# A change to a kernel

A Trainium2 kernel in raw Bass. Each change is traced through the code before it is run; then its result is given, and at the end why.

## The inputs

From the reference program:

~~~python
kernel_name = 'mk_seq_preln_d1_jaxref_r8_28c167'
~~~

The reference program's inputs, by name, type and shape:

~~~text
L0_attn_hidden_states: float32 [4, 1024, 256]
L0_attn_in_proj_w: float32 [768, 256]
L0_attn_dt_proj_w: float32 [256, 128]
L0_attn_dt_proj_b: float32 [256]
L0_attn_A_log: float32 [256, 32]
L0_attn_D_param: float32 [256]
L0_attn_out_proj_w: float32 [256, 256]
L0_attn_gate_w: float32 [704, 256]
L0_attn_up_w: float32 [704, 256]
L0_attn_down_w: float32 [256, 704]
L0_attn_norm1_w: float32 [256]
L0_attn_norm2_w: float32 [256]
L0_ffn_W1: float32 [1024, 256]
L0_ffn_W2: float32 [256, 1024]
L0_ffn_W3: float32 [1024, 256]
~~~

## The kernel

This version passes the check below. Parts that the changes do not touch are left out, as marked.

~~~python
from contextlib import ExitStack
import concourse.bass as bass
from concourse import mybir
F32 = mybir.dt.float32
F32R = mybir.dt.float32r
ALU = mybir.AluOpType
ACT = mybir.ActivationFunctionType
P = 128
D = 256
KD = D // P
SEQ = 1024
T = 512
SUB = T // P
TILES = 4 * SEQ // T
NS = 32
GH = 4
UH = 32
U = 2 * UH
FF = 704
GB = 5
H = 1024
HB = H // P
# ... lines 23 to 63 stand in the diff
    for u in range(U + 8):
        starts.append(starts[-1] + rate - SUM_COST * (u % 4 == 2))
    at, s, slots, ends = starts[FIRST_SLOT], FIRST_SLOT, {}, {}
    for q, (stage, k, n, c) in enumerate(PLAN):
        if (stage, k) in AFTER:
# ... lines 69 to 83 left out
STEPS, ENDS = next(placed for placed in (place_steps(r / 100) for r in range(120, 300)) if placed)
BANK = {step[:2]: q % RING for q, step in enumerate(PLAN)}
def build(nc, x, in_w, dt_w, dt_b, a_log, d_par, out_w, gu_w, down_w, n1, n2, w1, w3, w2, ident, pick, ysel, had, out):
    with ExitStack() as ctx:
        def sb(name, shape, dt=F32):
            return ctx.enter_context(nc.sbuf_tensor(name, shape, dt))
        def bank(name):
            return ctx.enter_context(nc.psum_tensor(name, [P, T], F32))
        def sem(name):
            return ctx.enter_context(nc.semaphore(name))
# ... lines 94 to 104 left out
        an_s = sb("an_s", [P, U])
        par_s = sb("par_s", [P, 8])
        half_s = sb("half_s", [P, 8])
        one_s = sb("one_s", [P, 2])
        kdt = sb("kdt", [P, 2, 2, T], F32R)
        b_s = sb("b_s", [P, 2, T])
        c_s = sb("c_s", [P, 2, T])
        xr_s = sb("xr_s", [P, 2, 2, T])
        zs_s = sb("zs_s", [P, 2, T])
        bt_s = sb("bt_s", [P, RUN * 4, T])
        h_s = sb("h_s", [P, 8, T])
        carry = sb("carry", [P, U])
        tok = sb("tok", [P, SUB, D])
        uT_s = sb("uT_s", [P, 2, KD, T])
# ... lines 119 to 130 stand in the diff
        had_s = th_s[:, 0, 0:P]
        hd_s = sb("hd_s", [P, HB, T])
        bn = sb("bn", [P, 3, SUB, 6])
        mv = sb("mv", [P, 2, SUB, 2])
        ve = sb("ve", [P, 3, 8])
        rs = sb("rs", [P, 3, 8])
# ... lines 137 to 144 stand in the diff
        l_x, l_xo, l_xrep, l_out = sem("l_x"), sem("l_xo"), sem("l_xrep"), sem("l_out")
        l_rows = sem("l_rows")
        l_dx = [sem(f"l_dx{k}") for k in range(4)]
        l_k = [sem(f"l_k{h}") for h in range(2)]
        l_b = [sem(f"l_b{h}") for h in range(2)]
        w_in, w_gu, w_out, w_an, w_zero, w_pick, w_had, w_w2, w_w2c = (
            sem(f"w_{n}") for n in ("in", "gu", "out", "an", "zero", "pick", "had", "w2", "w2c"))
        pe_dt, pe_y = sem("pe_dt"), sem("pe_y")
        mm = {s: sem(f"mm_{s}") for s in ("uT", "dtr", "xb", "dtp", "z", "c0", "c1", "out", "hT", "gate", "up", "down",
                                         "xT",
                                         "w1", "w3", "w2")}
# ... lines 156 to 172 stand in the diff
        def rows(dram, t):
            return dram[bass.ds(t * T, T), :].rearrange("(s p) d -> p s d", p=P)
        def bodies(eng, body):
# ... lines 176 to 182 stand in the diff
            body(LAST, 1, False, True, True)
            body(LAST + 1, 0, False, False, True)
        def known(i):
            return isinstance(i, int)
        def from_tile(i, least):
            return not known(i) or i >= least
        block = ctx.enter_context(nc.Block())
        @block.sync
        def _(sp):
# ... lines 192 to 204 left out
            def load_run(t, par, r):
# ... lines 206 to 213 left out
                if r >= 4 or from_tile(t, 1):
                    sp.wait_ge(v_sc, scanned)
                for g in range(GH):
                    src = dx_rows[par, h].rearrange("(a b g) t -> g b a t", a=4, g=GH)[g, p]
                    sp.dma_start(bt_s[NS * g:NS * g + NS, slot:slot + 4, :], src.partition_broadcast(NS))\
# ... lines 219 to 225 stand in the diff
                sp.wait_ge(v_dtl, made_dt)
                if from_tile(t, 1):
                    sp.wait_ge(pe_dt, spread_dt)
# ... lines 229 to 235 stand in the diff
                    by_pool = number((t - 1) * len(POOL_PAIRS) + made(POOL_PAIRS, 16 * h + 15))
                    tiles = number(t)
                    sp.wait_ge(v_bt, by_dve)
                    if POOL_PAIRS:
                        sp.wait_ge(g_bt, by_pool)
                    sp.wait_ge(a_b[h], tiles)
# ... lines 242 to 244 left out
            def body(i, par, pre, units, post):
                nt = i + 1
                if known(i) and i == -1:
                    sp.dma_start(had_s, had).then_inc(l_w["d"], 16)
                    sp.dma_start(hd_s[:, 0:4, :].rearrange("p a (b d) -> p (a b) d", d=D), w2).then_inc(l_w["d"], 16)
                    sp.dma_start(out_s[:, :, :], out_w).then_inc(l_w["e"], 16)
                    sp.dma_start(gu_s[:, :, :, :], gu_w).then_inc(l_w["e"], 16)
                    sp.dma_start(down_s[:, 0:GB, :], down_w[:, 0:GB, :]).then_inc(l_w["e"], 16)
                    sp.dma_start(down_s[0:64, GB, :], down_w[0:64, GB, :]).then_inc(l_w["e"], 16)
# ... lines 254 to 268 stand in the diff
                            for h in range(2):
# ... lines 270 to 287 stand in the diff
            bodies(sp, body)
# ... lines 289 to 295 stand in the diff
                     "w2": (v_o, 2)}
            def done(stage, k, tile):
                s, per = freed[stage]
                k = {"dtp1": 1}.get(stage, k)
# ... lines 300 to 320 left out
            def spread(i, u):
                h, p = u // UH, unit_channel(u)
                n = i * U + u
# ... lines 324 to 337 stand in the diff
                    last = nc.tensor.matmul(p_y[32 * j:32 * j + 32, :], ysel_s[:, 28 - 4 * row:60 - 4 * row],
                                            h_s[:, u % 8, :], start=(m % 8 == 0), stop=(m % 8 == 7))
                last.then_inc(pe_y, 1)
            def dense(q, j, i, par, on):
# ... lines 342 to 346 left out
                if stage in ("uT", "hT", "xT"):
# ... lines 348 to 350 left out
                    ins = nc.tensor.transpose(ps[:, P * j:P * j + P], tok[:, j, P * k:P * k + P], ident_s[:, :])
# ... lines 352 to 377 left out
                elif stage in ("w1", "w3"):
                    pe.wait_ge(a_xT, t * 2 + j + 1)
                    ins = nc.tensor.matmul(ps[:, :], (w1_s if stage == "w1" else w3_s)[:, j, P * k:P * k + P],
                                           nT[:, j, :], start=(j == 0), stop=(j == 1))
                else:
# ... lines 383 to 385 left out
                    ins = nc.tensor.matmul(ps[:, D * (j // 8):D * (j // 8) + D], hd_s[:, f, P * s:P * s + P],
                                           w2_s[:, f, :], start=(f == 0), stop=(f == HB - 1))
                if j == n - 1:
                    ins.then_inc(mm[stage[:3] if stage[:3] == "dtp" else stage], 1)
# ... lines 390 to 396 stand in the diff
            def body(i, par, pre, units, post):
# ... lines 398 to 404 stand in the diff
                    if known(i) and i == 0 and u == 0:
                        pe.wait_ge(w_w2c, 4)
                        pe.wait_ge(w_out, 3)
# ... lines 408 to 422 left out
        def _(act):
# ... lines 424 to 433 left out
            def scale_weights():
# ... lines 435 to 438 left out
                for k in range(KD):
                    A(gu_s[:, k, :, :], gu_s[:, k, :, :], ACT.Copy, scale=par_s[:, 2 + k:3 + k]).then_inc(w_gu, 1)
            def keep_w2():
                for k in range(4):
                    act.wait_ge(w_w2, k + 1)
                    src = (ring[k] if k < RING else p_y)[:, :].rearrange("p (b d) -> p b d", d=D)
                    A(w2_s[:, 2 * k:2 * k + 2, :], src, ACT.Copy).then_inc(w_w2c, 1)
# ... lines 446 to 452 stand in the diff
                        ins = A(dst[:, s, :], src[:, s, :], ACT.Copy, scale=scale[:, s:s + 1])
                    else:
# ... lines 455 to 493 stand in the diff
                    if units:
                        for k in range(2):
                            if u == ENDS["z", k] + 1:
                                act.wait_ge(mm["z"], i * 2 + k + 1)
                                if from_tile(i, 1):
                                    act.wait_ge(mm["out"], i * 2)
                                A(zs_s[:, k, :], ring[BANK["z", k]][:, :], ACT.Tanh, scale=0.5).then_inc(a_zt, 1)
                        if u == ENDS["c1", 0] + 1:
                            act.wait_ge(mm["c1"], i + 1)
# ... lines 503 to 515 stand in the diff
                        for k in range(2):
                            if u == ENDS["uT", k] + 1:
                                act.wait_ge(mm["uT"], nt * 2 + k + 1)
                                if from_tile(i, 1):
                                    act.wait_ge(mm["z"], i * 2)
# ... lines 521 to 526 left out
                        if u == ENDS["dtr", 0] + 1:
# ... lines 528 to 530 left out
                            A(dtr_s[:, :], ring[BANK["dtr", 0]][:, :], ACT.Copy).then_inc(a_dtr, 1)
                        if u == ENDS["xb", 0] + 1:
                            act.wait_ge(mm["xb"], nt + 1)
                            if from_tile(nt, 1):
                                act.wait_ge(l_xrep, nt * 128)
# ... lines 536 to 566 stand in the diff
                                if from_tile(pt, 1):
                                    act.wait_ge(mm["w3"], pt * HB)
                                A(nT[:, k, :], ring[BANK["hT", k]][:, :], ACT.Copy).then_inc(a_hT, 1)
                            if u == ENDS["xT", k] + 1:
                                act.wait_ge(mm["xT"], pt * 2 + k + 1)
# ... lines 572 to 574 left out
                        for f in range(GB + 1):
                            if u == ENDS["gate", f] + 1:
                                act.wait_ge(mm["gate"], pt * (GB + 1) + f + 1)
                                if f >= 2:
                                    act.wait_ge(v_mh, pt * (GB + 1) + f - 1)
                                elif from_tile(pt, 1):
                                    act.wait_ge(v_hd, pt * HB)
# ... lines 582 to 591 stand in the diff
                                if f >= 2:
                                    act.wait_ge(v_hd, pt * HB + f - 1)
                                else:
# ... lines 595 to 600 stand in the diff
            V = nc.vector
            V.memset(half_s[:, :], -0.5).then_inc(w_zero, 1)
            V.memset(one_s[:, :], 1.0).then_inc(w_zero, 1)
# ... lines 604 to 618 left out
            def drive(i, k):
                h, r = k // 16, k // 2
                two = slice(2 * k % 16, 2 * k % 16 + 2)
                if k == [p for p in DVE_PAIRS if p // 16 == h][0]:
# ... lines 623 to 629 stand in the diff
                if u % 2 == 0:
                    if k in POOL_PAIRS:
                        dve.wait_ge(g_bt, i * len(POOL_PAIRS) + made(POOL_PAIRS, k))
                    else:
                        dve.wait_ge(v_bt, i * len(DVE_PAIRS) + made(DVE_PAIRS, k))
                    if par:
# ... lines 636 to 658 stand in the diff
                dve.wait_ge(v_st, t * 4 + 4)
# ... lines 660 to 672 stand in the diff
                    if known(i) and i == -1 and u == ENDS["dtr", 0]:
                        butterflies()
                    if pre and (not known(i) or nt < LAST):
                        if u in (X_SLOT, X_SLOT + 1):
# ... lines 677 to 686 left out
                    if units:
                        for k in range(2):
                            if u == ENDS["z", k] + 2:
                                dve.wait_ge(a_zt, i * 2 + k + 1)
                                V.scalar_tensor_tensor(out=zs_s[:, k, :], in0=zs_s[:, k, :], scalar=1.0,
# ... lines 692 to 726 stand in the diff
                        gate_z(i, par, 0)
                    if post:
                        for k in range(2):
                            two = slice(2 * k, 2 * k + 2)
                            def view(stage):
                                return ring[BANK[stage, k]][:, :].rearrange("p (s d) -> p s d", d=D)
# ... lines 733 to 771 stand in the diff
                            if u == ENDS["gate", f] + 2:
                                dve.wait_ge(a_gt, m + 1)
                                V.scalar_tensor_tensor(out=th_s[0:n, f % 2, :], in0=th_s[0:n, f % 2, :], scalar=1.0,
                                                       in1=ring[BANK["gate", f]][0:n, :], op0=ALU.add, op1=ALU.mult)\
                                    .then_inc(v_ga, 1)
                            if u == (ENDS["up", f] + 2 if f < GB else ENDS["gate", f] + 2):
# ... lines 778 to 783 left out
                                up = ring[BANK["gate", f]][64:P, :] if f == GB else ring[BANK["up", f]][:, :]
# ... lines 785 to 802 left out
            bodies(dve, body)
        @block.gpsimd
        def _(pool):
# ... lines 806 to 814 stand in the diff
                G.tensor_tensor(mb[:, 0, :], nm[:, 0, :], rs[:, 0, :], ALU.mult).then_inc(g_r, 1)
            def drive(i, k):
                h, r = k // 16, k // 2
                two = slice(2 * k % 16, 2 * k % 16 + 2)
# ... lines 819 to 823 left out
            def body(i, par, pre, units, post):
                nt, pt, other = i + 1, i - 1, 1 - par
                for u in range(U):
# ... lines 827 to 829 left out
                    if units and u % 2:
                        h, k = u // UH, u // 2
                        two = slice(u % 8 - 1, u % 8 + 1)
# ... lines 833 to 835 left out
                        if par == 0:
                            G.tensor_tensor(carry[:, u - 1:u + 1], h_s[:, two, T - 1], one_s[:, :], ALU.mult)\
                                .then_inc(g_car, 1)
                            pool.wait_ge(g_car, i * (PAIRS // 2) + k + 1)
                        G.tensor_tensor(h_s[:, two, :], h_s[:, two, :],
                                        c_s[:, h, :].unsqueeze(1).broadcast_to([P, 2, T]), ALU.mult)\
                            .then_inc(g_hc, 1)
                    if pre:
# ... lines 844 to 865 stand in the diff
                                .then_inc(g_r2, 1)
                        for k in range(2):
                            if u == ENDS["out", 1] + 12 + 3 * k:
# ... lines 869 to 878 stand in the diff
                                .then_inc(g_rr2, 1)
                            pool.wait_ge(g_rr2, pt + 1)
                            G.tensor_tensor(mb[:, 1, 0:SUB], nm[:, 1, 0:SUB], rs[:, 2, 0:SUB], ALU.mult)\
# ... lines 882 to 888 stand in the diff
    import numpy as np
    import concourse.bacc as bacc
    from concourse.bass_utils import run_bass_kernel_spmd
# ... lines 892 to 898 left out
    gate, up = arr("attn_gate_w").T, arr("attn_up_w").T
    gu = np.concatenate([w[:, f * P:min(f * P + P, FF)] for f in range(GB + 1) for w in (gate, up)], axis=1)
    down = np.zeros(((GB + 1) * P, D), np.float32)
# ... lines 902 to 904 left out
    scale = 1.0 / (2 * H ** 0.5)
# ... lines 906 to 933 left out
    res = run_bass_kernel_spmd(nc, [arrays], core_ids=[0])
    return res.results[0]["out_0"]
~~~

## The check

Each version is built for the chip and then run in the instruction-level simulator with its race detector on. The run must end, and the outputs must be finite and agree with the reference within bounds. A version can fail by a data race, a semaphore race, a deadlock, NaN or inf, wrong values, a read of memory that it has not written, or a refusal by the build. The simulator fills memory that was never written with NaN and refuses most reads of bytes that still belong to an earlier tile.

## Change 1, to the kernel above

~~~diff
--- before.py
+++ after.py
@@ -23,41 +23,45 @@
 EPS = 1e-5
 LAST = TILES - 1
 PAIRS = U // 2
-POOL_PAIRS = [k for k in range(PAIRS) if k % 8 in (1, 4, 6)]
+POOL_PAIRS = [k for k in range(PAIRS) if k % 8 in (0, 3, 5)]
 DVE_PAIRS = [k for k in range(PAIRS) if k not in POOL_PAIRS]
 RUN = 4
 AHEAD = 3
 LEAD = 3
+B_SLOT = 30
 def made(pairs, k):
     return sum(p <= k for p in pairs)
+DT_BANK = [u % 3 for u in range(U - 1)] + [1]
+DT_GAP = [4, 2] + [3] * (U - 3) + [2]
 def unit_channel(u):
     j = u % UH
     return 8 * (j % 4) + j // 4
 PRE = {"uT", "dtr", "xb", "dtp0", "dtp1", "c0"}
 MID = {"z", "c1"}
-WIDE = 1.8
 PLAN = ([("c1", 0, 2, .86)]
         + [("uT", k, 4, .2) for k in range(2)]
         + [("dtr", 0, 2, .86)]
         + [("out", k, 4, .43) for k in range(2)]
-        + [("z", 0, 2, WIDE)]
-        + [("hT", k, 4, .11) for k in range(2)]
         + [("xb", 0, 2, .86)]
-        + [s for f in range(GB) for s in (("gate", f, 2, .86), ("up", f, 2, .86))
-           + ((("dtp0", 0, 1, .86),) if f == 3 else ())] + [("gate", GB, 2, .86)]
+        + [("z", k, 2, .86) for k in range(2)]
+        + [("hT", k, 4, .2) for k in range(2)]
+        + [s for f in range(GB) for s in (("gate", f, 2, .86), ("up", f, 2, .86))] + [("gate", GB, 2, .86)]
+        + [("dtp0", 0, 1, .86), ("dtp1", 0, 1, .86)]
         + [("down", k, 12, .43) for k in range(2)]
-        + [("z", 1, 2, WIDE)]
-        + [("xT", k, 4, .11) for k in range(2)]
         + [("c0", 0, 2, .86)]
+        + [("xT", k, 4, .2) for k in range(2)]
         + [s for f in range(HB) for s in (("w1", f, 2, .86), ("w3", f, 2, .86))]
-        + [("dtp1", 0, 1, .86)]
         + [("w2", k, 16, .43) for k in range(2)])
-GAP = 4
-AFTER = {("uT", 0): (None, 1), ("out", 0): (None, 3), ("hT", 0): (("out", 1), GAP), ("xT", 0): (("down", 1), GAP)}
+GAP = 5
+AFTER = {("uT", 0): (None, 1), ("out", 0): (None, 3), ("hT", 0): (("out", 1), GAP), ("down", 0): (("gate", GB), 2),
+         ("c0", 0): (("down", 1), 3), ("xT", 0): (("down", 1), GAP)}
 RING = 3
 FIRST_SLOT, LAST_SLOT = 0, 62
 X_SLOT = 58
-XL_SLOT = 4
+XL_SLOT = 54
+XO_SLOT = 44
+KEPT_SLOT = 5
+DT_STEP = 8
 SUM_COST = .9
 def place_steps(rate):
     starts = [0.0]
@@ -119,12 +123,10 @@
         kept = sb("kept", [P, 2, 2, SUB])
         dtr_s = sb("dtr_s", [P, T])
         xb_s = sb("xb_s", [P, T])
-        sp_e = sb("sp_e", [P, T])
-        sp_l = sb("sp_l", [P, T])
-        sp_r = sb("sp_r", [P, T])
-        sp_w = sb("sp_w", [P, T])
-        st_dt = sb("st_dt", [P, 2, T], F32R)
-        res = sb("res", [P, SUB, D])
+        dt_s = sb("dt_s", [P, 2, T])
+        dx_s = sb("dx_s", [P, T])
+        st_dt = sb("st_dt", [P, 2, 2, T], F32R)
+        res = sb("res", [P, 2, SUB, D])
         xo = sb("xo", [P, SUB, D])
         nT = sb("nT", [P, KD, T])
         th_s = sb("th_s", [P, 2, T])
@@ -137,8 +139,8 @@
         nm = sb("nm", [P, 2, 8])
         mb = sb("mb", [P, 2, 8])
         sq = sb("sq", [P, SUB])
-        p_dt = [bank(f"p_dt{k}") for k in range(2)]
-        p_b = [bank(f"p_b{k}") for k in range(2)]
+        p_dt = [bank(f"p_dt{k}") for k in range(3)]
+        p_b = bank("p_b")
         p_y = bank("p_y")
         ring = [bank(f"p_r{k}") for k in range(RING)]
         l_w = {w: sem(f"l_{w}") for w in ("a", "b", "c", "d", "e", "f")}
@@ -156,17 +158,16 @@
         a_dA, a_u, a_uT, a_xl, a_dtr, a_xb = (sem(f"a_{n}") for n in ("dA", "u", "uT", "xl", "dtr", "xb"))
         a_c = [sem(f"a_c{h}") for h in range(2)]
         a_b = [sem(f"a_b{h}") for h in range(2)]
-        a_abs, a_rel, a_e, a_l, a_dth, a_zt = (sem(f"a_{n}") for n in ("abs", "rel", "e", "l", "dth", "zt"))
+        a_sp, a_dt, a_dth, a_zt = (sem(f"a_{n}") for n in ("sp", "dt", "dth", "zt"))
         a_sq, a_hn, a_hT, a_gt, a_xn, a_xT, a_ft = (sem(f"a_{n}") for n in
                                                           ("sq", "hn", "hT", "gt", "xn", "xT", "ft"))
-        v_bt, v_sc, v_st, v_mv, v_ve, v_zs, v_w, v_ln, v_c, v_dtl, v_kept = (
-            sem(f"v_{n}") for n in ("bt", "sc", "st", "mv", "ve", "zs", "w", "ln", "c", "dtl", "kept"))
-        v_yf, v_yz, v_h, v_ms, v_ga, v_mh, v_x1, v_st2, v_mv2, v_ve2 = (
-            sem(f"v_{n}") for n in ("yf", "yz", "h", "ms", "ga", "mh", "x1", "st2", "mv2", "ve2"))
+        a_ve, a_kept, a_ms, a_ve2 = (sem(f"a_{n}") for n in ("ve", "kept", "ms", "ve2"))
+        v_bt, v_sc, v_st, v_mv, v_zs, v_dtl = (sem(f"v_{n}") for n in ("bt", "sc", "st", "mv", "zs", "dtl"))
+        v_yf, v_yz, v_h, v_ga, v_mh, v_x1, v_st2, v_mv2 = (
+            sem(f"v_{n}") for n in ("yf", "yz", "h", "ga", "mh", "x1", "st2", "mv2"))
         v_fa, v_hd, v_o = sem("v_fa"), sem("v_hd"), sem("v_o")
         g_rr, g_rr2, g_car, g_bt = sem("g_rr"), sem("g_rr2"), sem("g_car"), sem("g_bt")
-        g_hc, g_r, g_r2, g_r3, g_s, g_dt, g_dx, g_hx = (sem(f"g_{n}") for n in
-                                                            ("hc", "r", "r2", "r3", "s", "dt", "dx", "hx"))
+        g_hc, g_r, g_r2, g_r3, g_dx, g_hx = (sem(f"g_{n}") for n in ("hc", "r", "r2", "r3", "dx", "hx"))
         dx_rows = nc.dram_tensor("dx_rows", [2, 2, P, T], F32).ap()
         x_t = x.rearrange("b s d -> (b s) d")
         out_t = out.rearrange("b s d -> (b s) d")
@@ -176,7 +177,7 @@
             body(-1, 1, True, False, False)
             body(0, 0, True, True, False)
             body(1, 1, True, True, True)
-            with eng.Fori(1, LAST // 2) as pair:
+            for pair in range(1, LAST // 2):
                 body(pair * 2, 0, True, True, True)
                 body(pair * 2 + 1, 1, True, True, True)
             body(LAST - 1, 0, True, True, True)
@@ -219,7 +220,7 @@
                       .then_inc(l_dx[r % 4], 16)
             def keep_rows(t, par, h):
                 sp.wait_ge(g_dx, t * 2 + h + 1)
-                sp.dma_start(dx_rows[par, h], sp_w[:, :]).then_inc(l_rows, 16)
+                sp.dma_start(dx_rows[par, h], dx_s[:, :]).then_inc(l_rows, 16)
             def load_dt(t, h):
                 made_dt, spread_dt = number(t * 2 + h + 1), number((t - 1) * U + UH * (h + 1))
                 sp.wait_ge(a_dth, made_dt)
@@ -229,7 +230,7 @@
                 for part in range(2):
                     for q in range(2):
                         sp.dma_start(kdt[64 * part:64 * part + 64, h, q, :].bitcast(F32),
-                                     st_dt[64 * q:64 * q + 64, part, :].bitcast(F32)).then_inc(l_k[h], 16)
+                                     st_dt[64 * q:64 * q + 64, h, part, :].bitcast(F32)).then_inc(l_k[h], 16)
             def load_b(t, h):
                 if from_tile(t, 1):
                     by_dve = number((t - 1) * len(DVE_PAIRS) + made(DVE_PAIRS, 16 * h + 15))
@@ -254,15 +255,15 @@
                 if known(i) and i == 0:
                     sp.dma_start(w1_s[:, :, :], w1).then_inc(l_w["f"], 16)
                     sp.dma_start(w3_s[:, :, :], w3).then_inc(l_w["f"], 16)
-                if post:
-                    if from_tile(i - 1, 1):
-                        sp.wait_ge(l_out, (i - 1) * 16)
-                    sp.dma_start(xo[:, :, :], rows(x_t, i - 1)).then_inc(l_xo, 16)
                 for u in range(U):
                     if u % 4 == 0:
                         r = u // 4 + AHEAD
                         if (units if r < 16 else pre):
                             load_run(i + r // 16, par if r < 16 else 1 - par, r % 16)
+                    if units and u == XO_SLOT:
+                        if from_tile(i, 1):
+                            sp.wait_ge(g_hx, i * 2)
+                        sp.dma_start(xo[:, :, :], rows(x_t, i)).then_inc(l_xo, 16)
                     if pre:
                         if u == ENDS["xb", 0] + 2:
                             sp.wait_ge(a_xb, nt + 1)
@@ -270,18 +271,18 @@
                                 for g in range(GH):
                                     sp.dma_start(xr_s[g:P:GH, 1 - par, h, :], xb_s[NS * h:NS * h + NS, :])\
                                       .then_inc(l_xrep, 16)
-                        if u == ENDS["dtp0", 0] + 9:
+                        if u == ENDS["dtp1", 0] + 6:
                             keep_rows(nt, 1 - par, 0)
-                        if u == 32:
+                        if u == max(32, ENDS["dtp1", 0] + DT_STEP):
                             load_dt(nt, 0)
                         if u == 34:
                             load_b(nt, 0)
+                        if u == 42:
+                            keep_rows(nt, 1 - par, 1)
                         if u == 40 and (not known(i) or nt < LAST):
                             if post:
                                 sp.wait_ge(mm["xT"], i * 2)
                             sp.dma_start(tok[:, :, :], rows(x_t, nt + 1)).then_inc(l_x, 16)
-                        if u == ENDS["dtp1", 0] + 9:
-                            keep_rows(nt, 1 - par, 1)
                         if u == 63:
                             load_b(nt, 1)
                             load_dt(nt, 1)
@@ -289,7 +290,7 @@
             sp.wait_ge(l_out, 16 * TILES)
         @block.tensor
         def _(pe):
-            freed = {"uT": (a_uT, 2), "dtr": (a_dtr, 1), "xb": (a_xb, 1), "dtp0": (a_rel, 2), "dtp1": (a_rel, 2),
+            freed = {"uT": (a_uT, 2), "dtr": (a_dtr, 1), "xb": (a_xb, 1), "dtp0": (a_sp, 2), "dtp1": (a_sp, 2),
                      "z": (v_zs, 2), "c0": (a_c[0], 1), "c1": (a_c[1], 1), "out": (v_h, 2), "hT": (a_hT, 2),
                      "gate": (v_ga, GB + 1),
                      "up": (v_mh, GB + 1), "down": (v_x1, 2), "xT": (a_xT, 2), "w1": (v_fa, HB), "w3": (v_hd, HB),
@@ -324,14 +325,14 @@
                 sel = pick_s[:, p % 16, :]
                 if u % UH == 0:
                     pe.wait_ge(l_k[h], (i + 1) * 64)
-                if u >= 2 or from_tile(i, 1):
-                    pe.wait_ge(v_sc, n - 1)
-                nc.tensor.matmul(p_dt[u % 2][:, :], sel, kdt[:, h, p // 16, :], start=True, stop=True)\
+                if u >= 3 or from_tile(i, 1):
+                    pe.wait_ge(v_sc, n - DT_GAP[u] + 1)
+                nc.tensor.matmul(p_dt[DT_BANK[u]][:, :], sel, kdt[:, h, p // 16, :], start=True, stop=True)\
                     .then_inc(pe_dt, 1)
             def sum_states(i, m):
                 pe.wait_ge(g_hc, i * PAIRS + 2 * m + 2)
                 if m % 8 == 0 and (m or from_tile(i, 1)):
-                    pe.wait_ge(v_yf, i * 2 + m // 8)
+                    pe.wait_ge(v_yz, i * 2 + m // 8)
                 for j in range(4):
                     u = 4 * m + j
                     row = unit_channel(u) % 8
@@ -390,7 +391,7 @@
             def transform_w2():
                 pe.wait_ge(w_had, 6)
                 pe.wait_ge(a_c[0], 1)
-                pe.wait_ge(a_rel, 2)
+                pe.wait_ge(a_sp, 2)
                 for k in range(4):
                     ps = ring[k] if k < RING else p_y
                     nc.tensor.matmul(ps[:, :], had_s, hd_s[:, 4 + k, :], start=True, stop=True).then_inc(w_w2, 1)
@@ -398,7 +399,7 @@
                 def on(stage):
                     return pre if stage in PRE else units if stage in MID else post
                 for u in range(U):
-                    if known(i) and i == -1 and u == ENDS["dtp1", 0] + 1:
+                    if known(i) and i == -1 and u == ENDS["c0", 0] + 1:
                         transform_w2()
                     if known(i) and i == 1 and u == 0:
                         pe.wait_ge(l_w["f"], 32)
@@ -446,7 +447,15 @@
             def decay(i, u):
                 act.wait_ge(pe_dt, i * U + u + 1)
                 c = UH * (u // UH) + unit_channel(u)
-                A(p_dt[u % 2][:, :], p_dt[u % 2][:, :], ACT.Exp, scale=an_s[:, c:c + 1]).then_inc(a_dA, 1)
+                A(p_dt[DT_BANK[u]][:, :], p_dt[DT_BANK[u]][:, :], ACT.Exp, scale=an_s[:, c:c + 1]).then_inc(a_dA, 1)
+            def x_spread(t):
+                act.wait_ge(v_mv, t * 4 + 4)
+                if from_tile(t, 1):
+                    act.wait_ge(g_r, t)
+                A(ve[:, 0, 0:SUB], mv[:, 0, :, 1], ACT.Copy, bias=EPS)
+                A(ve[:, 0, SUB:], mv[:, 0, :, 1], ACT.Copy, scale=1.0 + EPS, bias=EPS * EPS)
+                A(nm[:, 0, 0:SUB], mv[:, 0, :, 0], ACT.Copy, scale=-1.0)
+                A(nm[:, 0, SUB:], mv[:, 0, :, 0], ACT.Copy, scale=-1.0).then_inc(a_ve, 1)
             def normalise(dst, src, scale, bias, signal):
                 for s in range(SUB):
                     if bias is None:
@@ -455,39 +464,29 @@
                         ins = A(dst[:, s, :], src[:, s, :], ACT.Identity, scale=scale[:, s:s + 1],
                                 bias=bias[:, s:s + 1])
                 ins.then_inc(signal, 1)
-            def softplus(t, u, h):
-                s0 = ENDS[f"dtp{h}", 0]
-                m = t * 2 + h
+            def softplus(t, u):
+                s0 = ENDS["dtp1", 0]
                 if u == s0 + 1:
-                    act.wait_ge(mm["dtp"], m + 1)
-                    if h or from_tile(t, 1):
-                        act.wait_ge(v_c, m)
-                        act.wait_ge(g_dt, m)
-                    if h and from_tile(t, 1) or from_tile(t, 2):
-                        act.wait_ge(v_yz, m - 2)
-                    v = ring[BANK[f"dtp{h}", 0]][:, :]
-                    A(sp_e[:, :], v, ACT.Abs, bias=par_s[:, 4 + h:5 + h]).then_inc(a_abs, 1)
-                    A(sp_r[:, :], v, ACT.Relu, bias=par_s[:, 4 + h:5 + h]).then_inc(a_rel, 1)
-                    act.wait_ge(a_abs, m + 1)
-                    A(sp_e[:, :], sp_e[:, :], ACT.Exp, scale=-1.0).then_inc(a_e, 1)
-                if u == s0 + 3:
-                    act.wait_ge(v_w, m + 1)
-                    if h or from_tile(t, 1):
-                        act.wait_ge(v_dtl, m)
-                    A(sp_l[:, :], sp_w[:, :], ACT.Ln).then_inc(a_l, 1)
-                if u == s0 + 8:
-                    if h:
-                        act.wait_ge(l_k[0], (t + 1) * 64)
-                    elif from_tile(t, 1):
-                        act.wait_ge(l_k[1], t * 64)
-                    act.wait_ge(g_dt, m + 1)
-                    A(st_dt[:, 0, :], sp_l[:, :], ACT.Copy).then_inc(a_dth, 1)
+                    for h in range(2):
+                        m = t * 2 + h
+                        act.wait_ge(mm["dtp"], m + 1)
+                        if from_tile(t, 1):
+                            act.wait_ge(g_dx, m - 1)
+                            act.wait_ge(v_dtl, m - 1)
+                        A(dt_s[:, h, :], ring[BANK[f"dtp{h}", 0]][:, :], ACT.Softplus, bias=par_s[:, 4 + h:5 + h])\
+                            .then_inc(a_sp, 1)
+                for h in range(2):
+                    if u == s0 + 2 + h:
+                        act.wait_ge(a_sp, t * 2 + h + 1)
+                        if from_tile(t, 1):
+                            act.wait_ge(l_k[h], t * 64)
+                        A(st_dt[:, h, 0, :], dt_s[:, h, :], ACT.Copy).then_inc(a_dth, 1)
             def body(i, par, pre, units, post):
                 nt, pt, other = i + 1, i - 1, 1 - par
                 for u in range(U):
                     if known(i) and i == -1 and u == ENDS["dtp0", 0] + 5:
                         scale_weights()
-                    if known(i) and i == -1 and u == ENDS["dtp1", 0] + 5:
+                    if known(i) and i == -1 and u == ENDS["c0", 0] + 5:
                         keep_w2()
                     if (units if u + 1 < U else pre):
                         decay(i + (u + 1) // U, (u + 1) % U)
@@ -503,13 +502,24 @@
                             if from_tile(i, 1):
                                 act.wait_ge(g_hc, i * PAIRS)
                             A(c_s[:, 1, :], ring[BANK["c1", 0]][:, :], ACT.Copy).then_inc(a_c[1], 1)
-                        if u == 8:
+                        if u == B_SLOT:
                             act.wait_ge(l_b[1], (i + 1) * 64)
-                            A(p_b[1][:, :], b_s[:, 1, :], ACT.Copy).then_inc(a_b[1], 1)
+                            act.wait_ge(v_bt, i * len(DVE_PAIRS) + made(DVE_PAIRS, 15))
+                            A(p_b[:, :], b_s[:, 1, :], ACT.Copy).then_inc(a_b[1], 1)
                     if pre:
-                        if u == 44:
+                        if u == X_SLOT + 3 and (not known(i) or nt < LAST):
+                            x_spread(nt + 1)
+                        if u == KEPT_SLOT:
+                            act.wait_ge(g_r, nt + 1)
+                            if post:
+                                act.wait_ge(a_xl, i)
+                            A(kept[:, other, 0, :], rs[:, 0, 0:SUB], ACT.Copy)
+                            A(kept[:, other, 1, :], mb[:, 0, 0:SUB], ACT.Copy).then_inc(a_kept, 1)
+                        if u == B_SLOT + UH:
                             act.wait_ge(l_b[0], (nt + 1) * 64)
-                            A(p_b[0][:, :], b_s[:, 0, :], ACT.Copy).then_inc(a_b[0], 1)
+                            if units:
+                                act.wait_ge(v_bt, nt * len(DVE_PAIRS))
+                            A(p_b[:, :], b_s[:, 0, :], ACT.Copy).then_inc(a_b[0], 1)
                         if u == 0:
                             act.wait_ge(g_r, nt + 1)
                             normalise(tok, tok, rs[:, 0, SUB:], mb[:, 0, SUB:], a_u)
@@ -536,31 +546,40 @@
                                 act.wait_ge(l_b[0], nt * 64)
                                 act.wait_ge(l_b[1], nt * 64)
                             A(xb_s[:, :], ring[BANK["xb", 0]][:, :], ACT.Copy).then_inc(a_xb, 1)
-                        for h in range(2):
-                            softplus(nt, u, h)
+                        softplus(nt, u)
+                    if units and u == XL_SLOT:
+                        act.wait_ge(l_xo, (i + 1) * 16)
+                        act.wait_ge(a_kept, i + 1)
+                        if from_tile(i, 2):
+                            act.wait_ge(l_out, (i - 1) * 16)
+                        normalise(res[:, par], xo, kept[:, par, 0, :], kept[:, par, 1, :], a_xl)
                     if post:
-                        if u == XL_SLOT:
-                            act.wait_ge(l_xo, (pt + 1) * 16)
-                            act.wait_ge(v_kept, pt + 1)
-                            if from_tile(pt, 1):
-                                act.wait_ge(a_xn, pt)
-                                act.wait_ge(v_o, pt * 2)
-                            normalise(res, xo, kept[:, other, 0, :], kept[:, other, 1, :], a_xl)
                         for k in range(2):
-                            if u == ENDS["out", k] + 1:
+                            if u == ENDS["out", k] + 2:
                                 act.wait_ge(v_h, pt * 2 + k + 1)
                                 if k == 0 and from_tile(pt, 1):
                                     act.wait_ge(v_hd, pt * HB)
                                 for s in (2 * k, 2 * k + 1):
-                                    ins = A(th_s[:, s // 2, D * (s % 2):D * (s % 2) + D], res[:, s, :], ACT.Square,
-                                            accum_out=sq[:, s:s + 1])
+                                    ins = A(th_s[:, s // 2, D * (s % 2):D * (s % 2) + D], res[:, other, s, :],
+                                            ACT.Square, accum_out=sq[:, s:s + 1])
                                 ins.then_inc(a_sq, 1)
                     if post:
-                        if u == ENDS["out", 1] + 3:
+                        if u == ENDS["out", 1] + 2:
+                            act.wait_ge(a_sq, pt * 2 + 2)
+                            if from_tile(pt, 1):
+                                act.wait_ge(g_r2, pt)
+                            A(ve[:, 1, 0:SUB], sq[:, :], ACT.Copy, scale=1.0 / D, bias=EPS).then_inc(a_ms, 1)
+                        if u == ENDS["down", 1] + 2:
+                            act.wait_ge(v_mv2, pt * 4 + 4)
+                            if from_tile(pt, 1):
+                                act.wait_ge(g_r3, pt)
+                            A(ve[:, 2, 0:SUB], mv[:, 1, :, 1], ACT.Copy, bias=EPS)
+                            A(nm[:, 1, 0:SUB], mv[:, 1, :, 0], ACT.Copy, scale=-1.0).then_inc(a_ve2, 1)
+                        if u == ENDS["out", 1] + 4:
                             act.wait_ge(g_r2, pt + 1)
                             if pre:
                                 act.wait_ge(mm["uT"], nt * 2 + 2)
-                            normalise(tok, res, rs[:, 1, :], None, a_hn)
+                            normalise(tok, res[:, other], rs[:, 1, :], None, a_hn)
                         for k in range(2):
                             if u == ENDS["hT", k] + 1:
                                 act.wait_ge(mm["hT"], pt * 2 + k + 1)
@@ -582,10 +601,10 @@
                                 n = 64 if f == GB else P
                                 A(th_s[0:n, f % 2, :], ring[BANK["gate", f]][0:n, :], ACT.Tanh, scale=0.5)\
                                     .then_inc(a_gt, 1)
-                        if u == ENDS["down", 1] + 2:
+                        if u == ENDS["down", 1] + 4:
                             act.wait_ge(g_r3, pt + 1)
                             act.wait_ge(mm["hT"], pt * 2 + 2)
-                            normalise(tok, res, rs[:, 2, :], mb[:, 1, :], a_xn)
+                            normalise(tok, res[:, other], rs[:, 2, :], mb[:, 1, :], a_xn)
                         for f in range(HB):
                             if u == ENDS["w1", f] + 1:
                                 act.wait_ge(mm["w1"], pt * HB + f + 1)
@@ -595,6 +614,7 @@
                                     act.wait_ge(v_mh, (pt + 1) * (GB + 1))
                                 A(th_s[:, f % 2, :], ring[BANK["w1", f]][:, :], ACT.Tanh, scale=0.5)\
                                     .then_inc(a_ft, 1)
+            x_spread(0)
             bodies(act, body)
         @block.vector
         def _(dve):
@@ -623,7 +643,7 @@
                     dve.wait_ge(a_b[h], i + 1)
                 dve.wait_ge(l_dx[r % 4], (i * 4 + r // 4 + 1) * 64)
                 V.tensor_tensor(bt_s[:, two, :], bt_s[:, two, :],
-                                p_b[h][:, :].unsqueeze(1).broadcast_to([P, 2, T]), ALU.mult).then_inc(v_bt, 1)
+                                p_b[:, :].unsqueeze(1).broadcast_to([P, 2, T]), ALU.mult).then_inc(v_bt, 1)
             def scan(i, par, u):
                 n, k = i * U + u, u // 2
                 dve.wait_ge(a_dA, n + 1)
@@ -636,23 +656,22 @@
                         dve.wait_ge(g_car, (i - 1) * (PAIRS // 2) + k + 1)
                 if u >= 8 or from_tile(i, 1):
                     dve.wait_ge(pe_y, i * (U // 4) + u // 4 - 1)
-                V.tensor_tensor_scan(h_s[:, u % 8, :], p_dt[u % 2][:, :], bt_s[:, u % 16, :],
+                V.tensor_tensor_scan(h_s[:, u % 8, :], p_dt[DT_BANK[u]][:, :], bt_s[:, u % 16, :],
                                      carry[:, u:u + 1] if par else 0.0, ALU.mult, ALU.add).then_inc(v_sc, 1)
             def gate_y(t, par, h):
                 m = t * 2 + h
                 dve.wait_ge(pe_y, t * (U // 4) + 8 * h + 8)
-                dve.wait_ge(g_dt, min(m + 3, TILES * 2) if known(t) else m + 3)
-                V.scalar_tensor_tensor(out=sp_r[:, :], in0=xr_s[:, par, h, :], scalar=par_s[:, 6 + h:7 + h],
+                V.scalar_tensor_tensor(out=p_y[:, :], in0=xr_s[:, par, h, :], scalar=par_s[:, 6 + h:7 + h],
                                        in1=p_y[:, :], op0=ALU.mult, op1=ALU.add).then_inc(v_yf, 1)
             def gate_z(t, par, h):
                 dve.wait_ge(v_yf, t * 2 + h + 1)
                 dve.wait_ge(v_zs, t * 2 + h + 1)
-                V.tensor_tensor(zs_s[:, h, :], sp_r[:, :], zs_s[:, h, :], ALU.mult).then_inc(v_yz, 1)
+                V.tensor_tensor(zs_s[:, h, :], p_y[:, :], zs_s[:, h, :], ALU.mult).then_inc(v_yz, 1)
             def x_stats(t, s):
                 if s == 0:
                     dve.wait_ge(l_x, (t + 1) * 16)
                 if from_tile(t, 1):
-                    dve.wait_ge(v_ve, t)
+                    dve.wait_ge(a_ve, t)
                 for k in (s, s + 1):
                     V.bn_stats(bn[:, 0, k, :], tok[:, k, :]).then_inc(v_st, 1)
             def x_moments(t):
@@ -660,13 +679,6 @@
                 V.tensor_copy(nm[:, 1, 4:5], half_s[:, 0:1])
                 for s in range(SUB):
                     V.bn_aggr(mv[:, 0, s, :], bn[:, 0, s, :]).then_inc(v_mv, 1)
-                dve.wait_ge(v_mv, t * 4 + 4)
-                if from_tile(t, 1):
-                    dve.wait_ge(g_r, t)
-                V.tensor_scalar(ve[:, 0, 0:SUB], mv[:, 0, :, 1], EPS, None, ALU.add)
-                V.tensor_scalar(ve[:, 0, SUB:], mv[:, 0, :, 1], 1.0 + EPS, EPS * EPS, ALU.mult, ALU.add)
-                V.tensor_scalar(nm[:, 0, 0:SUB], mv[:, 0, :, 0], -1.0, None, ALU.mult)
-                V.tensor_scalar(nm[:, 0, SUB:], mv[:, 0, :, 0], -1.0, None, ALU.mult).then_inc(v_ve, 1)
             def body(i, par, pre, units, post):
                 nt, pt, other = i + 1, i - 1, 1 - par
                 for u in range(U):
@@ -692,35 +704,14 @@
                                                        in1=ring[BANK["z", k]][:, :], op0=ALU.add, op1=ALU.mult)\
                                     .then_inc(v_zs, 1)
                     if pre:
-                        if u == XL_SLOT + 1:
-                            dve.wait_ge(g_r, nt + 1)
-                            if post:
-                                dve.wait_ge(a_xl, i)
-                            V.tensor_copy(kept[:, other, 0, :], rs[:, 0, 0:SUB])
-                            V.tensor_copy(kept[:, other, 1, :], mb[:, 0, 0:SUB]).then_inc(v_kept, 1)
                         for h in range(2):
-                            s0, m = ENDS[f"dtp{h}", 0], nt * 2 + h
-                            if u == s0 + 2:
-                                dve.wait_ge(a_e, m + 1)
-                                if h or from_tile(nt, 1):
-                                    dve.wait_ge(l_rows, m * 16)
-                                V.tensor_scalar(sp_w[:, :], sp_e[:, :], 1.0, None, ALU.add).then_inc(v_w, 1)
-                            if u == s0 + 4:
-                                dve.wait_ge(a_l, m + 1)
-                                V.scalar_tensor_tensor(out=sp_l[:, :], in0=sp_w[:, :], scalar=-1.0, in1=sp_l[:, :],
-                                                       op0=ALU.add, op1=ALU.min).then_inc(v_ln, 1)
-                            if u == s0 + 5:
-                                dve.wait_ge(v_ln, m + 1)
-                                V.scalar_tensor_tensor(out=sp_w[:, :], in0=sp_w[:, :], scalar=-1.0, in1=sp_e[:, :],
-                                                       op0=ALU.add, op1=ALU.subtract).then_inc(v_c, 1)
-                            if u == s0 + 9:
-                                if h:
-                                    dve.wait_ge(l_k[0], (nt + 1) * 64)
-                                elif from_tile(nt, 1):
-                                    dve.wait_ge(l_k[1], nt * 64)
+                            s0, m = ENDS["dtp1", 0], nt * 2 + h
+                            if u == s0 + 4 + 2 * h:
+                                if from_tile(nt, 1):
+                                    dve.wait_ge(l_k[h], nt * 64)
                                 dve.wait_ge(a_dth, m + 1)
-                                V.tensor_tensor(st_dt[:, 1, :], sp_l[:, :], st_dt[:, 0, :].bitcast(F32), ALU.subtract)\
-                                    .then_inc(v_dtl, 1)
+                                V.tensor_tensor(st_dt[:, h, 1, :], dt_s[:, h, :], st_dt[:, h, 0, :].bitcast(F32),
+                                                ALU.subtract).then_inc(v_dtl, 1)
                     if units and u == 36:
                         gate_y(i, par, 0)
                     if units and u == 37:
@@ -733,39 +724,29 @@
                             if u == ENDS["out", k] + 1:
                                 dve.wait_ge(mm["out"], pt * 2 + k + 1)
                                 dve.wait_ge(a_xl, pt + 1)
-                                V.tensor_tensor(res[:, two, :], view("out"), res[:, two, :], ALU.add)\
+                                V.tensor_tensor(res[:, other, two, :], view("out"), res[:, other, two, :], ALU.add)\
                                     .then_inc(v_h, 1)
                             if u == ENDS["down", k] + 1:
                                 dve.wait_ge(mm["down"], pt * 2 + k + 1)
                                 dve.wait_ge(g_hx, pt * 2 + k + 1)
-                                V.tensor_tensor(res[:, two, :], view("down"), res[:, two, :], ALU.add)\
+                                V.tensor_tensor(res[:, other, two, :], view("down"), res[:, other, two, :], ALU.add)\
                                     .then_inc(v_x1, 1)
                             if u == ENDS["down", k] + 2 - k:
                                 dve.wait_ge(v_x1, pt * 2 + k + 1)
                                 for s in (2 * k, 2 * k + 1):
-                                    V.bn_stats(bn[:, 1, s, :], res[:, s, :]).then_inc(v_st2, 1)
+                                    V.bn_stats(bn[:, 1, s, :], res[:, other, s, :]).then_inc(v_st2, 1)
                                 if k == 1:
                                     dve.wait_ge(v_st2, pt * 4 + 4)
+                                    if from_tile(pt, 1):
+                                        dve.wait_ge(a_ve2, pt)
                                     V.tensor_copy(nm[:, 1, 5:6], half_s[:, 0:1])
                                     for s in range(SUB):
                                         V.bn_aggr(mv[:, 1, s, :], bn[:, 1, s, :]).then_inc(v_mv2, 1)
                             if u == min(ENDS["w2", k] + 2, U - 1):
                                 dve.wait_ge(mm["w2"], pt * 2 + k + 1)
-                                dve.wait_ge(g_hx, pt * 2 + 2)
-                                V.tensor_tensor(xo[:, two, :], view("w2"), res[:, two, :], ALU.add)\
+                                dve.wait_ge(a_xn, pt + 1)
+                                V.tensor_tensor(res[:, other, two, :], view("w2"), res[:, other, two, :], ALU.add)\
                                     .then_inc(v_o, 1)
-                        if u == ENDS["out", 1] + 2:
-                            dve.wait_ge(a_sq, pt * 2 + 2)
-                            if from_tile(pt, 1):
-                                dve.wait_ge(g_r2, pt)
-                            V.tensor_scalar(ve[:, 1, 0:SUB], sq[:, :], 1.0 / D, EPS, ALU.mult, ALU.add)\
-                                .then_inc(v_ms, 1)
-                        if u == ENDS["down", 1] + 1:
-                            dve.wait_ge(v_mv2, pt * 4 + 4)
-                            if from_tile(pt, 1):
-                                dve.wait_ge(g_r3, pt)
-                            V.tensor_scalar(ve[:, 2, 0:SUB], mv[:, 1, :, 1], EPS, None, ALU.add)
-                            V.tensor_scalar(nm[:, 1, 0:SUB], mv[:, 1, :, 0], -1.0, None, ALU.mult).then_inc(v_ve2, 1)
                         for f in range(GB + 1):
                             m = pt * (GB + 1) + f
                             n = 64 if f == GB else P
@@ -806,9 +787,9 @@
             G = nc.gpsimd
             pool.wait_ge(w_zero, 2)
             def x_norm(t):
-                pool.wait_ge(v_ve, t + 1)
+                pool.wait_ge(a_ve, t + 1)
                 if from_tile(t, 1):
-                    pool.wait_ge(v_kept, t)
+                    pool.wait_ge(a_kept, t)
                     pool.wait_ge(a_u, t)
                 G.tensor_tensor(rs[:, 0, :], ve[:, 0, :], half_s[:, :], ALU.pow).then_inc(g_rr, 1)
                 pool.wait_ge(g_rr, t + 1)
@@ -844,22 +825,17 @@
                         if u == X_SLOT + 3 and (not known(i) or nt < LAST):
                             x_norm(nt + 1)
                         for h in range(2):
-                            s0, m = ENDS[f"dtp{h}", 0], nt * 2 + h
-                            if u == s0 + 5:
-                                pool.wait_ge(v_c, m + 1)
-                                G.tensor_tensor(sp_l[:, :], sp_l[:, :], sp_w[:, :], ALU.subtract).then_inc(g_s, 1)
-                            if u == s0 + 6:
-                                pool.wait_ge(a_rel, m + 1)
-                                pool.wait_ge(g_s, m + 1)
-                                G.tensor_tensor(sp_l[:, :], sp_l[:, :], sp_r[:, :], ALU.add).then_inc(g_dt, 1)
-                            if u == s0 + 7:
-                                pool.wait_ge(g_dt, m + 1)
+                            s0, m = ENDS["dtp1", 0], nt * 2 + h
+                            if u == s0 + 4 + 8 * h:
+                                pool.wait_ge(a_sp, m + 1)
                                 pool.wait_ge(l_xrep, (nt + 1) * 128)
-                                G.tensor_tensor(sp_w[:, :], sp_l[:, :], xr_s[:, other, h, :], ALU.mult)\
+                                if h or from_tile(nt, 1):
+                                    pool.wait_ge(l_rows, m * 16)
+                                G.tensor_tensor(dx_s[:, :], dt_s[:, h, :], xr_s[:, other, h, :], ALU.mult)\
                                     .then_inc(g_dx, 1)
                     if post:
                         if u == ENDS["out", 1] + 2:
-                            pool.wait_ge(v_ms, pt + 1)
+                            pool.wait_ge(a_ms, pt + 1)
                             if from_tile(pt, 1):
                                 pool.wait_ge(a_hn, pt)
                             G.tensor_tensor(rs[:, 1, 0:SUB], ve[:, 1, 0:SUB], half_s[:, 0:SUB], ALU.pow)\
@@ -869,10 +845,10 @@
                                 pool.wait_ge(a_hn, pt + 1)
                                 pool.wait_ge(l_xo, (pt + 1) * 16)
                                 two = slice(2 * k, 2 * k + 2)
-                                G.tensor_tensor(res[:, two, :], res[:, two, :], xo[:, two, :], ALU.add)\
+                                G.tensor_tensor(res[:, other, two, :], res[:, other, two, :], xo[:, two, :], ALU.add)\
                                     .then_inc(g_hx, 1)
                         if u == ENDS["down", 1] + 1:
-                            pool.wait_ge(v_ve2, pt + 1)
+                            pool.wait_ge(a_ve2, pt + 1)
                             if from_tile(pt, 1):
                                 pool.wait_ge(a_xn, pt)
                             G.tensor_tensor(rs[:, 2, 0:SUB], ve[:, 2, 0:SUB], half_s[:, 0:SUB], ALU.pow)\
@@ -882,7 +858,7 @@
                                 .then_inc(g_r3, 1)
                 if post:
                     pool.wait_ge(v_o, pt * 2 + 2)
-                    pool.dma_start(rows(out_t, pt), xo[:, :, :]).then_inc(l_out, 16)
+                    pool.dma_start(rows(out_t, pt), res[:, other]).then_inc(l_out, 16)
             x_norm(0)
             bodies(pool, body)
 def kernel(**inputs):
~~~

### Trace

1. The diff, in order.
- Constants: POOL_PAIRS becomes k%8 in (0,3,5); adds B_SLOT, DT_BANK and DT_GAP; reorders PLAN and AFTER; moves XL_SLOT; adds XO, KEPT and DT_STEP.
- SBUF: `sp_*` go; `dt_s` and `dx_s` are new; `st_dt` and `res` double.
- PSUM: `p_dt` 3 banks, `p_b` 1.
- Semaphores: a_sp, a_dt, a_ve, a_kept, a_ms, a_ve2 replace several.
- `Fori` becomes a Python loop.
- SP: dx_s rows, st_dt by h, xo loaded at slot 44, keep_rows moved.
- PE: freed uses a_sp; v_sc wait by DT_GAP; sum_states waits v_yz; transform_w2 moves to c0+1.
- ACT: x_spread, Softplus, p_b copies at 30 and 62, kept, xl at 54, ms and ve2.
- DVE: shared p_b, p_y gated in place, w2 sum into res.
- Pool: only the dx product remains of softplus; output DMA comes from res.

2. Space. PSUM: 3+1+1+3 = 8 banks, all 8. SBUF per partition: `sp_*` 8 KiB removed; dt_s 4, dx_s 2, st_dt +4, res +4 added; net +6 KiB. The visible large buffers sum to about 142 KiB; weights are declared in left-out lines, so the total cannot be formed. Whether the name `dt_s` is already taken there is also unprinted.

3. The loop: TILES=8, LAST=7, range(1,3) gives tiles 2..5, then 6, 7 and body 8. Every tile occurs once. The `known` tests at -1, 0 and 1 do not match the new integers.

4. p_dt rotation. DT_BANK: 0,1,2,…; unit 60→0, 61→1, 62→2, 63→1; next tile 0→0, 1→1, 2→2. DT_GAP has 2+61+1 = 64 entries. Unit 63 waits v_sc ≥ n-1, so scan 61 is complete. Next unit 0 waits n-3: scan 60. Unit 1 waits n-1: scan 63, bank 1's last user. Unit 2 waits for scan 63, though bank 2 was last used by 62; stricter, harmless. In the first tile, units 0..2 meet fresh banks and unit 3 waits v_sc ≥ 1. No bank is written while scanned.

5. Single p_b. Half 1: ACT at slot 30 waits `v_bt >= i*20+made(DVE_PAIRS,15)`. Pool has 12 pairs, DVE 20; pair 15 (15%8=7) is DVE, so all half-0 readers are finished. The first half-1 DVE pair is 17, since 16 is a Pool pair, and it waits a_b[1] ≥ i+1. Half 0 of the next tile: ACT at slot 62 waits v_bt ≥ nt*20, past pair 31. Pair 1 is the first reader and waits a_b[0]. Overwrites are ordered both ways.

6. Can step 5 form a cycle? ACT issues decay(31) before the copy at slot 30; decay(31) needs spread 31, which needs scan 28. At slot 62 decay(63) needs scan 61. A cycle would form with drive(17) ahead of scan 28 on DVE, or with next-tile drive(1) ahead of scan 61. The drive call is in left-out lines. If DVE's lead is three slots, pairs 15, 17 and next 1 fall at 27, 31 and 63, which fit 30 and 62. If it is three pairs at even slots before the scan, the queue would lock. The printed lines do not settle this.

7. Softplus data. For m=2t+h ACT waits `g_dx >= m-1` and `v_dtl >= m-1`, the previous tile's Pool and DVE readers of dt_s[h]. The hi copy waits a_sp, and l_k[h] ≥ t*64, the four DMAs of the previous tile. DVE waits a_dth ≥ m+1, then writes part 1 of the same h. SP waits a_dth and v_dtl before loading kdt. dx_s: Pool waits l_rows ≥ m*16. For t=0, h=1 this is 16, the keep of h=0; for t=1, h=0 it is 32. All reuse is covered.

8. Does keep_rows order lock? keep_rows(0) is at dtp1+6, keep_rows(1) at 42. Reversal would need dtp1 ≥ 37. Costs up to dtp1 are about 36 of a total near 91 over 63 slots, so dtp1 ends somewhere in the middle twenties, plus gaps. The placement body is partly hidden, but the order appears safe.

9. gate_y writes p_y with one PSUM tensor input (p_y) and xr_s from SBUF; gate_z reads p_y once. The PSUM rule of the Trainium skill allows one PSUM tensor input for VectorE, and fp32 output is legal. The next matmul group at m=8 waits `v_yz >= 2i+1`, after gate_z at slot 37. gate_z needs v_zs, and z now precedes gate/up, so it is early. For m=0 the wait is v_yz ≥ 2i, the previous tile's second gate. scan 36 needs only pe_y through m=7, so DVE reaches slot 37. Closed.

10. kept and xl. Body i at slot 5 writes kept[other] for nt after g_r ≥ nt+1 and a_xl ≥ i. The next body reads it as kept[par] with a_kept ≥ i+1. x_norm(nt+1) waits a_kept ≥ nt+1, already made in this body. xo at slot 44 waits g_hx ≥ 2i, the two previous adds; the older ACT read precedes these through a_xl, v_h, a_sq and a_hn. xl reads it with l_xo ≥ (i+1)*16.

11. res halves. Tile 2 writes res[0] after l_out ≥ 16, the store of tile 0; tile 7 uses res[1] after l_out ≥ 96. Could the next store's increments meet that wait? Pool stores tile i-1 only after slot 63 of body i, whose last products need scan 63 and therefore ACT past slot 54. Ordered. The w2 sum waits a_xn, so ACT has read res; for the stats DVE has already waited `v_st2`. Body 8 has par=0, other=1, right for tile 7.

12. Statistics. x_spread waits v_mv ≥ 4t+4 and g_r ≥ t; x_stats waits a_ve ≥ t before bn and then mv are reused; x_norm waits a_ve. ve[:,1] waits a_sq and g_r2. ve[:,2] waits v_mv2 and g_r3, and DVE waits a_ve2 before mv[:,1] is rewritten. Pool at down1+1 waits for ACT slot down1+2; ACT's decays there need scans fed by Pool products already issued. The formulas agree: var+EPS, var*(1+EPS)+EPS², and -mean. Copy with immediate scale and bias fits the ScalarE affine.

13. transform_w2 at c0+1: a_c[0] ≥ 1 comes after uT, dtr and xb on ACT, and a_sp ≥ 2 covers dtp. No later PRE stage runs in body -1, and body 0 waits w_w2c ≥ 4. Closed.

14. `ACT.Softplus` with a per-partition bias: the Trainium skill's listed functions end in an ellipsis and do not say it is supported. Mathematically it equals the removed abs/exp/ln chain. Refusal is possible but not shown.

15. No printed line gives a fault. The riskiest access is the p_b overwrite, closed for data by `act.wait_ge(v_bt, ...)`. Residual risks are the unprinted drive placement (deadlock), then Softplus, space or a name clash (build or values). A pass is the forecast.

Verdict before the run: it passes the check (chance of passing: 70 in 100).

### Result

The version passed the check. It also gave the right result on a Trainium2 chip.

## Why change 1 passed

A near version deadlocked:

~~~text
DeadlockException: Deadlock detected!
simulate(): machine quiescent with 10 timeline(s) still parked — deadlock:
  Core 0: ACT waits for PE, PE waits for ACT.
  Core 0: ACT is stuck at I-5298 (Activation, kernel.py:446): w_w2 (Sem126) is 0 and must be >= 1. PE I-1105 (Matmult, kernel.py:397) would add 1, but comes 1 instruction after I-1104, where PE is stuck; 3 more instructions would add to it.
  Core 0: PE is stuck at I-1104 (EventSemaphore, just before kernel.py:397): a_c0 (Sem152) is 0 and must be >= 1. ACT I-5306 (Activation, kernel.py:536) would add 1, but comes 4 instructions after I-5298, where ACT is stuck; 7 more instructions would add to it.
[cut]
~~~

From that version to this one:

~~~diff
--- before.py
+++ after.py
@@ -400,5 +400,5 @@
                     return pre if stage in PRE else units if stage in MID else post
                 for u in range(U):
-                    if known(i) and i == -1 and u == ENDS["dtp1", 0] + 1:
+                    if known(i) and i == -1 and u == ENDS["c0", 0] + 1:
                         transform_w2()
                     if known(i) and i == 1 and u == 0:
@@ -474,5 +474,5 @@
                             act.wait_ge(g_dx, m - 1)
                             act.wait_ge(v_dtl, m - 1)
-                        A(dt_s[:, h, :], ring[BANK[f"dtp{h}", 0]][:, :], ACT.Exp, bias=par_s[:, 4 + h:5 + h])\
+                        A(dt_s[:, h, :], ring[BANK[f"dtp{h}", 0]][:, :], ACT.Softplus, bias=par_s[:, 4 + h:5 + h])\
                             .then_inc(a_sp, 1)
                 for h in range(2):
@@ -487,5 +487,5 @@
                     if known(i) and i == -1 and u == ENDS["dtp0", 0] + 5:
                         scale_weights()
-                    if known(i) and i == -1 and u == ENDS["dtp1", 0] + 5:
+                    if known(i) and i == -1 and u == ENDS["c0", 0] + 5:
                         keep_w2()
                     if (units if u + 1 < U else pre):
~~~

The change moves `("c0", 0, 2, .86)` behind both dtp stages in `PLAN`. That makes the one-time w2 work the easiest place to break. `transform_w2` on PE has `pe.wait_ge(a_c[0], 1)` before its matmuls, and `keep_w2` on ACT starts with `act.wait_ge(w_w2, k + 1)`. ACT must therefore issue its c0 copy before `keep_w2`.

Here both calls follow c0: `u == ENDS["c0", 0] + 1` on PE and `u == ENDS["c0", 0] + 5` on ACT. The ACT copy of c0 is in left-out lines. It likely sits at c0's end plus one, as the c1 copy does. c0 is also the last `PRE` stage of body -1, so its copy comes after the earlier ring users.

The near version kept `ENDS["dtp1", 0]` on both sides. Its message names the cycle. ACT I-5298 waits for `w_w2` at 0. PE I-1105 would raise it but is behind I-1104, which waits for `a_c0`. ACT I-5306 would raise that, 4 instructions after I-5298. The rule, from code and message, is that a queue cannot reach an increment placed behind its own blocked wait.

The near version's `ACT.Exp` plays no part in this deadlock; the run stopped before its outputs could be compared.

The trace in hindsight. Step 13 decided the relevant place, but only in part. It showed that `a_c[0]` comes after uT, dtr and xb, and that c0 is the last `PRE` stage. It did not test `keep_w2` on ACT against the c0 copy, which is the order the near version broke.

Step 6 rested on the unprinted drive placement, step 2 on unprinted weights and a possible name clash, and step 8 on partly hidden placement code. Step 14 left `ACT.Softplus` open. The result settles these for this version: it built, did not lock, and gave the right result in the simulator and on the chip. The exact drive slots remain unknown.

To carry over. When a stage is moved in a static plan, check every one-time block anchored to another stage's end: where the partner reaches its increment only behind its own wait on this in-order queue, the increment that the partner waits for must be issued before this queue's own wait on the partner.
